# Reordering of the steady-state step on Pool, TensorE and VectorE in a hand-synchronised attention plus FFN kernel

A Trainium2 kernel in raw Bass, reviewed for correctness before it was run.

## The reference

~~~python
import numpy as np
import jax
import jax.numpy as jnp
def _softmax(x, axis=-1):
    return jax.nn.softmax(x, axis=axis)
def _gelu(x):
    return jax.nn.gelu(x, approximate=True)
def _silu(x):
    return jax.nn.silu(x)
def _sigmoid(x):
    return jax.nn.sigmoid(x)
def _layernorm(x, axis=-1, eps=1e-05):
    m = jnp.mean(x, axis=axis, keepdims=True)
    v = jnp.var(x, axis=axis, keepdims=True)
    return (x - m) / jnp.sqrt(v + eps)
def _scatter_add(tgt, idx, src, axis=0):
    return tgt.at[idx].add(src)
def _segment_sum(src, seg, n):
    return jax.ops.segment_sum(src, seg, n)
kernel_name = 'mk_seq_postln_d1_jaxref_r8_b71119'
def setup_inputs(seed: int=0):
    np.random.seed(seed)
    _w = jnp.asarray
    def _L0_attn_setup():
        import jax, jax.numpy as jnp
        import numpy as np
        HID = 128
        NH = 16
        HD = HID // NH
        RANK = 16
        B, L = (2, 256)
        key = jax.random.key(seed)
        ks = jax.random.split(key, 9)
        s = 0.02
        return {'x': jax.random.normal(ks[0], (B, L, HID), dtype=jnp.float32), 'Wq': jax.random.normal(ks[1], (HID, HID), dtype=jnp.float32) * s, 'Wk': jax.random.normal(ks[2], (HID, HID), dtype=jnp.float32) * s, 'Wv': jax.random.normal(ks[3], (HID, HID), dtype=jnp.float32) * s, 'Wg': jax.random.normal(ks[4], (HID, HID), dtype=jnp.float32) * s, 'Wgk1': jax.random.normal(ks[5], (HID, RANK), dtype=jnp.float32) * s, 'Wgk2': jax.random.normal(ks[6], (RANK, HID), dtype=jnp.float32) * s, 'bgk2': jnp.zeros((HID,), dtype=jnp.float32), 'gamma': jnp.ones((HID,), dtype=jnp.float32), 'beta': jnp.zeros((HID,), dtype=jnp.float32), 'Wout': jax.random.normal(ks[7], (HID, HID), dtype=jnp.float32) * s}
    _L0_attn_in = _L0_attn_setup()
    def _L0_ffn_setup():
        import jax, jax.numpy as jnp
        import numpy as np
        D_IN, D_HID = (128, 512)
        def _ternary(key, shape):
            return jax.random.randint(key, shape, -1, 2).astype(jnp.float32)
        def _tlin(x, w, s):
            return jnp.einsum('bsi,oi->bso', x, w) * s
        key = jax.random.key(seed)
        ks = jax.random.split(key, 12)
        inv = lambda fan: 1.0 / np.sqrt(fan).astype(np.float32)
        return {'x': jax.random.normal(ks[0], (4, 256, D_IN), dtype=jnp.float32), 'w1_w': _ternary(ks[1], (D_HID, D_IN)), 'w1_s': jax.random.uniform(ks[2], (D_HID,), dtype=jnp.float32) * inv(D_IN), 'w2_w': _ternary(ks[3], (D_HID, D_IN)), 'w2_s': jax.random.uniform(ks[4], (D_HID,), dtype=jnp.float32) * inv(D_IN), 'h1_w': _ternary(ks[5], (D_HID, D_HID)), 'h1_s': jax.random.uniform(ks[6], (D_HID,), dtype=jnp.float32) * inv(D_HID), 'h2_w': _ternary(ks[7], (D_HID, D_HID)), 'h2_s': jax.random.uniform(ks[8], (D_HID,), dtype=jnp.float32) * inv(D_HID), 'w3_w': _ternary(ks[9], (D_IN, D_HID)), 'w3_s': jax.random.uniform(ks[10], (D_IN,), dtype=jnp.float32) * inv(D_HID)}
    _L0_ffn_in = _L0_ffn_setup()
    _d = {'L0_attn_x': _L0_attn_in['x'], 'L0_attn_Wq': _L0_attn_in['Wq'], 'L0_attn_Wk': _L0_attn_in['Wk'], 'L0_attn_Wv': _L0_attn_in['Wv'], 'L0_attn_Wg': _L0_attn_in['Wg'], 'L0_attn_Wgk1': _L0_attn_in['Wgk1'], 'L0_attn_Wgk2': _L0_attn_in['Wgk2'], 'L0_attn_bgk2': _L0_attn_in['bgk2'], 'L0_attn_gamma': _L0_attn_in['gamma'], 'L0_attn_beta': _L0_attn_in['beta'], 'L0_attn_Wout': _L0_attn_in['Wout'], 'L0_ffn_w1_w': _L0_ffn_in['w1_w'], 'L0_ffn_w1_s': _L0_ffn_in['w1_s'], 'L0_ffn_w2_w': _L0_ffn_in['w2_w'], 'L0_ffn_w2_s': _L0_ffn_in['w2_s'], 'L0_ffn_h1_w': _L0_ffn_in['h1_w'], 'L0_ffn_h1_s': _L0_ffn_in['h1_s'], 'L0_ffn_h2_w': _L0_ffn_in['h2_w'], 'L0_ffn_h2_s': _L0_ffn_in['h2_s'], 'L0_ffn_w3_w': _L0_ffn_in['w3_w'], 'L0_ffn_w3_s': _L0_ffn_in['w3_s']}
    _x0 = _d['L0_attn_x']
    _d['L0_attn_x'] = jax.random.normal(jax.random.fold_in(jax.random.key(seed), 1), (4, 512, 128), dtype=_x0.dtype)
    del _x0
    return _d
def reference(L0_attn_x, L0_attn_Wq, L0_attn_Wk, L0_attn_Wv, L0_attn_Wg, L0_attn_Wgk1, L0_attn_Wgk2, L0_attn_bgk2, L0_attn_gamma, L0_attn_beta, L0_attn_Wout, L0_ffn_w1_w, L0_ffn_w1_s, L0_ffn_w2_w, L0_ffn_w2_s, L0_ffn_h1_w, L0_ffn_h1_s, L0_ffn_h2_w, L0_ffn_h2_s, L0_ffn_w3_w, L0_ffn_w3_s):
    def _L0_attn_ref(x, Wq, Wk, Wv, Wg, Wgk1, Wgk2, bgk2, gamma, beta, Wout):
        import jax, jax.numpy as jnp
        import numpy as np
        HID = 128
        NH = 16
        HD = HID // NH
        RANK = 16
        B, L = (2, 256)
        Bb, Ll, Hid = x.shape
        H, Dh = (NH, HD)
        q = (x @ Wq).reshape(Bb, Ll, H, Dh)
        k = (x @ Wk).reshape(Bb, Ll, H, Dh)
        v = (x @ Wv).reshape(Bb, Ll, H, Dh)
        gk = (jax.nn.log_sigmoid(x @ Wgk1 @ Wgk2 + bgk2) / 16.0).reshape(Bb, Ll, H, Dh)
        qT = jnp.transpose(q, (1, 0, 2, 3))
        kT = jnp.transpose(k, (1, 0, 2, 3))
        vT = jnp.transpose(v, (1, 0, 2, 3))
        gT = jnp.transpose(gk, (1, 0, 2, 3))
        def step(state, inp):
            qt, kt, vt, gt = inp
            gate = jnp.exp(gt)
            state = state * gate[..., None] + vt[..., None] * kt[..., None, :]
            out_t = jnp.einsum('bhvk,bhk->bhv', state, qt)
            return (state, out_t)
        state0 = jnp.zeros((Bb, H, Dh, Dh), dtype=x.dtype)
        _, outs = jax.lax.scan(step, state0, (qT, kT, vT, gT))
        out = jnp.transpose(outs, (1, 0, 2, 3)).reshape(Bb, Ll, Hid)
        mu = out.mean(-1, keepdims=True)
        var = out.var(-1, keepdims=True)
        out = (out - mu) / jnp.sqrt(var + 1e-05) * gamma + beta
        out = out * jax.nn.silu(x @ Wg)
        return out @ Wout
    def _L0_ffn_ref(x, w1_w, w1_s, w2_w, w2_s, h1_w, h1_s, h2_w, h2_s, w3_w, w3_s):
        import jax, jax.numpy as jnp
        import numpy as np
        D_IN, D_HID = (128, 512)
        def _ternary(key, shape):
            return jax.random.randint(key, shape, -1, 2).astype(jnp.float32)
        def _tlin(x, w, s):
            return jnp.einsum('bsi,oi->bso', x, w) * s
        h = jax.nn.silu(_tlin(x, w1_w, w1_s)) * _tlin(x, w2_w, w2_s)
        h = jax.nn.gelu(_tlin(h, h1_w, h1_s), approximate=False)
        h = jax.nn.gelu(_tlin(h, h2_w, h2_s), approximate=False)
        return _tlin(h, w3_w, w3_s)
    x = L0_attn_x
    x = _layernorm(x + _L0_attn_ref(x, L0_attn_Wq, L0_attn_Wk, L0_attn_Wv, L0_attn_Wg, L0_attn_Wgk1, L0_attn_Wgk2, L0_attn_bgk2, L0_attn_gamma, L0_attn_beta, L0_attn_Wout), axis=-1)
    x = _layernorm(x + _L0_ffn_ref(x, L0_ffn_w1_w, L0_ffn_w1_s, L0_ffn_w2_w, L0_ffn_w2_s, L0_ffn_h1_w, L0_ffn_h1_s, L0_ffn_h2_w, L0_ffn_h2_s, L0_ffn_w3_w, L0_ffn_w3_s), axis=-1)
    return x
_drawn_inputs = setup_inputs
def setup_inputs(seed=0):
    import zlib
    import numpy as np
    out = dict(_drawn_inputs(seed))
    spreads = {'L0_attn_bgk2': (0.0, 2.0), 'L0_attn_gamma': (1.0, 0.6), 'L0_attn_beta': (0.0, 2.0)}
    factors = {'L0_attn_Wgk1': 64.0,
     'L0_attn_Wgk2': 64.0,
     'L0_ffn_w1_w': 8.0,
     'L0_ffn_w1_s': 8.0,
     'L0_ffn_w2_w': 8.0,
     'L0_ffn_w2_s': 8.0,
     'L0_ffn_h1_w': 8.0,
     'L0_ffn_h1_s': 8.0,
     'L0_ffn_h2_w': 8.0,
     'L0_ffn_h2_s': 8.0,
     'L0_ffn_w3_w': 8.0,
     'L0_ffn_w3_s': 8.0}
    for name, (base, spread) in spreads.items():
        noise = np.random.default_rng([zlib.crc32(name.encode()), seed]).standard_normal(out[name].shape)
        drawn = base * np.exp(spread * noise) if base else spread * noise
        out[name] = jnp.asarray(drawn.astype(out[name].dtype))
    for name, factor in factors.items():
        out[name] = (out[name] * factor).astype(out[name].dtype)
    return out
~~~

## The kernel before

This version passed the check below.

Parts that the change does not touch are left out, as marked.

~~~python
from contextlib import ExitStack
import concourse.bass as bass
from concourse import mybir
P = 128
F32 = mybir.dt.float32
F32R = mybir.dt.float32r
ALU = mybir.AluOpType
ACT = mybir.ActivationFunctionType
EPS = 1e-5
GATE_SCALE = 1.0 / 16.0
SILU_SET, GELU_SET = "silu_and_others", "gelu_and_others"
def gla_ffn_kernel(nc, x, xT0, proj, gk1T, gk2, bias, cols, Wout, w12T, hT, w3T, w3s, out):
    B, L, HID = x.shape
    RANK = gk1T.shape[0]
    D_HID = w12T.shape[2]
    HEADS = 16
    DH = HID // HEADS
    TILES = L // P
    OB = D_HID // P
    HALF = P // 2
    assert HID == P and L == 512 and DH == 8 and OB == 4
    with ExitStack() as ctx:
        def sb(name, shape, dt=F32):
            return ctx.enter_context(nc.sbuf_tensor(name, shape, dt))
        def sem(name):
            return ctx.enter_context(nc.semaphore(name))
# ... lines 27 to 30 left out
        ROW = L * 4
# ... lines 32 to 53 left out
        VECS = 4 * OB + 3
# ... lines 55 to 75 left out
        q_swap = nc.dram_tensor("q_swap", [2, B - 1, HALF, L], F32).ap()
# ... lines 77 to 95 left out
        SLOTS = 3
# ... lines 97 to 104 left out
        A = [ctx.enter_context(nc.psum_tensor(f"att{i}", [P, L], F32)) for i in range(4)]
        F = [ctx.enter_context(nc.psum_tensor(f"ffn{i}", [P, L], F32)) for i in range(4)]
# ... lines 107 to 202 left out
        e_minus_ready = sem("e_minus_ready")
        e_shift_ready = sem("e_shift_ready")
        w3_tok_loaded = sem("w3_tok_loaded")
        w3_scaled = sem("w3_scaled")
# ... lines 207 to 224 left out
        WG = len(weight_groups)
        ALL_BLOCKS = [(layer, o) for layer in range(3) for o in range(OB)]
        ON_POOL = [(0, 0), (0, 1), (0, 2), (1, 0), (1, 1)]
        ON_DVE = [(0, 3), (1, 2), (1, 3), (2, 1), (2, 0), (2, 2), (2, 3)]
# ... lines 229 to 243 left out
        LAST_HID = (A[2], A[3], A[1], A[0])
        X_BANK = (None, F[0], F[1], F[2])
        Z_BANK = (A[3], F[3], F[0], F[1])
        KV_BANKS = ((A[1], A[2]), (F[3], F[2]), (F[3], F[2]), (F[3], F[2]))
        Q_BANK = (A[0], F[0], F[0], A[1])
        G_BANK = (F[1], F[0], F[2], F[3])
# ... lines 250 to 292 left out
        def _(pool):
# ... lines 294 to 320 left out
                            pool.wait_ge(uT_ready, DH * b)
                    pool.wait_ge(kv_copied, 2 * b + j // 2 + 1)
                    k_b = kv_tok[:, b, j, 0:HID].rearrange("p (h k) -> p k h", k=DH)
                    v_b = kv_tok[:, b, j, HID:2 * HID].rearrange("p (h v) -> p h v", v=DH)
                    nc.gpsimd.tensor_tensor(
                        u_tok[:, j].rearrange("p k (h v) -> p k h v", v=DH),
                        v_b.unsqueeze(1).to_broadcast([P, DH, HEADS, DH]),
                        k_b.unsqueeze(3).to_broadcast([P, DH, HEADS, DH]), ALU.mult).then_inc(u_ready, 1)
            def sum_over_k(b, ks):
                for k in ks:
                    pool.wait_ge(y_ready, DH * b + k + 1)
                    if k == 1:
                        if not (isinstance(b, int) and b == 0):
                            pool.wait_ge(oT_ready, b)
                        first = y[:, 0]
                    else:
                        pool.wait_ge(summed, (DH - 3) * b + k - 1)
                        first = o_acc[:]
                    nc.gpsimd.tensor_tensor(o_acc[:], first, y[:, k % 4], ALU.add).then_inc(summed, 1)
            def rstd_of(b, var, var_ready, rstd, rstd_ready):
                pool.wait_ge(var_ready, b + 1)
                nc.gpsimd.tensor_tensor(rstd[:], var[:], half_neg[:], ALU.pow).then_inc(rstd_ready, 1)
            def o_rstd_of(b):
                rstd_of(b, o_var, o_var_ready, o_rstd, o_rstd_ready)
            def r_rstd_of(b):
                rstd_of(b, r_var, r_var_ready, r_rstd, r_rstd_ready)
            def e_rstd_of(b):
                pool.wait_ge(out_ready, TILES * b + 1)
                rstd_of(b, e_var, e_var_ready, e_rstd, e_rstd_ready)
                pool.wait_ge(e_rstd_ready, b + 1)
                pool.wait_ge(e_minus_ready, b + 1)
                nc.gpsimd.tensor_tensor(e_shift[:], e_minus[:], e_rstd[:], ALU.mult).then_inc(e_shift_ready, 1)
            def rest(b, layer, o):
                if layer == 0:
                    pool.wait_ge(f1_hi_ready, OB * b + o + 1)
                    pool.wait_ge(f1_ready, OB * b + o + 1)
                else:
                    pool.wait_ge(gelu_ready, 2 * OB * b + OB * (layer - 1) + o + 1)
                hi, lo = hidden[layer]
                nc.gpsimd.tensor_tensor(lo[:, o], full_block(layer, o), hi[:, o].bitcast(F32),
                                        ALU.subtract).then_inc(pool_rested, 1)
            def weight_lo(n):
                raw, hi, lo, (raw_loaded, hi_loaded) = weight_groups[n]
                pool.wait_ge(raw_loaded, 16)
                pool.wait_ge(hi_loaded, 16)
                nc.gpsimd.tensor_tensor(lo, raw, hi.bitcast(F32), ALU.subtract).then_inc(wT_lo_ready, 1)
            def first_layer(b, follows):
                rest(b, 0, 0)
                rest(b, 0, 1)
                rest(b, 0, 2)
                if follows:
                    sum_over_k(b + 1, (1, 2))
            def attention_end(a, tiles, last_tiles):
                o_rstd_of(a)
                if a >= 2:
                    e_rstd_of(a - 2)
                outer_products(a + 1, tiles)
                r_rstd_of(a)
                outer_products(a + 1, last_tiles)
            def ffn_middle(b, follows):
                sum_over_k(b + 1, range(3, DH - 2))
                rest(b, 1, 0)
                rest(b, 1, 1)
                if follows:
                    outer_products(b + 2, (0, 1))
            pool.dma_start(w12_hi[:], w12T).then_inc(w12_hi_loaded, 16)
            pool.dma_start(h_hi[:, 0], hT[:, 0]).then_inc(h1_hi_loaded, 16)
            pool.dma_start(h_hi[:, 1], hT[:, 1]).then_inc(h2_hi_loaded, 16)
            pool.dma_start(w3_hi[:], w3T).then_inc(w3_hi_loaded, 16)
            weight_lo(0)
            weight_lo(1)
            sum_over_k(0, (1,))
            weight_lo(2)
            sum_over_k(0, (2,))
            weight_lo(3)
            sum_over_k(0, (3, 4, 5))
            weight_lo(4)
            weight_lo(5)
            pool.wait_ge(o_ready, 1)
            outer_products(1, (0,))
            attention_end(0, (1, 2), (3,))
            first_layer(0, True)
            ffn_middle(0, True)
            attention_end(1, (2,), (3,))
            first_layer(1, True)
            ffn_middle(1, True)
            attention_end(2, (2,), (3,))
            first_layer(2, True)
            ffn_middle(2, False)
            attention_end(B - 1, (), ())
            first_layer(B - 1, False)
            pool.wait_ge(w3_tok_loaded, 32)
            nc.gpsimd.tensor_tensor(w3_tok[:], w3_tok[:], w3_row[:].unsqueeze(1).to_broadcast([P, OB, HID]),
                                    ALU.mult).then_inc(w3_scaled, 1)
            e_rstd_of(B - 2)
            for j in range(TILES):
                col = slice(j, j + 1)
                pool.wait_ge(e_var_ready, B + j)
                nc.gpsimd.tensor_tensor(e_rstd[:, col], e_var[:, col], half_neg[:, col],
                                        ALU.pow).then_inc(e_rstd_ready, 1)
                if j < TILES - 1:
                    pool.wait_ge(e_rstd_ready, B + j)
                    pool.wait_ge(e_minus_ready, B + j)
                    pool.wait_ge(out_ready, TILES * (B - 1) + 1)
                    nc.gpsimd.tensor_tensor(e_shift[:, col], e_minus[:, col], e_rstd[:, col],
                                            ALU.mult).then_inc(e_shift_ready, 1)
        @block.tensor
        def _(pe):
            def three_passes(ps, wh, wl, mh, ml, start=True, stop=True, before_lo=None):
                nc.tensor.matmul(ps, wh, mh, start=start, stop=False)
                nc.tensor.matmul(ps, wl, mh, start=False, stop=False)
                if before_lo is not None:
                    pe.wait_ge(*before_lo)
                return nc.tensor.matmul(ps, wh, ml, start=False, stop=stop)
# ... lines 435 to 539 left out
            def transpose_x2(b):
# ... lines 541 to 543 left out
                last.then_inc(x2T_ready, 1)
            def bank_read(b, layer, o):
                if layer == 0:
                    pe.wait_ge(f1_ready, OB * b + o + 1)
                else:
                    pe.wait_ge(gelu_ready, 2 * OB * b + OB * (layer - 1) + o + 1)
                if (layer, o) not in ON_POOL:
                    pe.wait_ge(*rested(b, layer, o))
            def ffn_in(b, o, with_lo):
                if o == 0:
                    pe.wait_ge(x2_hi_ready, b + 1)
                    if isinstance(b, int) and b == 0:
                        pe.wait_ge(beta_part_added, 2)
                if o == 1 and isinstance(b, int) and b == 0:
                    pe.wait_ge(beta_part_added, B)
                if o == 1:
                    pe.wait_ge(yT_ready, b + 1)
                if o >= 2:
                    pe.wait_ge(silu_a_ready, OB * b + o - 1)
                for n, ready in ((0, a_ready), (1, b_ready)):
                    bank = F[(2 * o + n) % 4]
                    if n == 1 and o >= 2:
                        bank_read(b, 0, o - 2)
                    nc.tensor.matmul(bank[:], w12_hi[:, n, tile(o)], x2_hi[:], start=True, stop=False)
                    if with_lo:
                        nc.tensor.matmul(bank[:], w12_lo[:, n, tile(o)], x2_hi[:], start=False, stop=False)
                    if o == 0 and n == 0:
                        pe.wait_ge(x2_lo_ready, b + 1)
                    nc.tensor.matmul(bank[:], w12_hi[:, n, tile(o)], x2_lo[:], start=False,
                                     stop=True).then_inc(ready, 1)
            def ffn_hidden(b, layer, o, with_lo):
                src_hi = hidden[layer - 1][0]
                bank = out_bank(layer, o)
                if layer == 1 and o in (0, 2):
                    pe.wait_ge(silu_a_ready, OB * b + OB - 1 + o // 2)
                elif layer == 1:
                    bank_read(b, 0, OB - 2 + o // 2)
                else:
                    bank_read(b, 1, LAYER_2_BANK[o])
                for c in range(OB):
                    if layer == 1:
                        pe.wait_ge(f1_hi_ready, OB * b + c + 1)
                    else:
                        pe.wait_ge(gelu_hi_ready, 2 * OB * b + c + 1)
                    nc.tensor.matmul(bank[:], h_hi[:, layer - 1, c, tile(o)], src_hi[:, c],
                                     start=(c == 0), stop=False)
                    if with_lo:
                        nc.tensor.matmul(bank[:], h_lo[:, layer - 1, c, tile(o)], src_hi[:, c],
                                         start=False, stop=False)
            def ffn_hidden_rest(b, layer, o):
                for c in range(OB):
                    pe.wait_ge(*rested(b, layer - 1, c))
                    last = nc.tensor.matmul(out_bank(layer, o)[:], h_hi[:, layer - 1, c, tile(o)],
                                            hidden[layer - 1][1][:, c], start=False, stop=(c == OB - 1))
                last.then_inc(hid_ready, 1)
            def ffn_out_hi(b, with_lo):
                bank_read(b, 2, 1)
                for c in range(OB):
                    pe.wait_ge(gelu_hi_ready, 2 * OB * b + OB + c + 1)
                    nc.tensor.matmul(W3_BANK[:], w3_hi[:, c], f1_hi[:, c], start=(c == 0), stop=False)
                    if with_lo:
                        nc.tensor.matmul(W3_BANK[:], w3_lo[:, c], f1_hi[:, c], start=False, stop=False)
            def ffn_out_rest(b):
                for c in range(OB):
                    pe.wait_ge(*rested(b, 2, c))
                    last = nc.tensor.matmul(W3_BANK[:], w3_hi[:, c], f1_lo[:, c], start=False, stop=(c == OB - 1))
                last.then_inc(w3_ready, 1)
            def last_hidden_1(with_lo):
                b = B - 1
                pe.wait_ge(o_stats_ready, TILES * B)
                pe.wait_ge(gated, B)
                pe.wait_ge(x2_lo_ready, B)
                pe.wait_ge(e_sum_ready, B)
                def hi(c, o):
                    nc.tensor.matmul(LAST_HID[o][:], h_hi[:, 0, c, tile(o)], f1_hi[:, c], start=(c == 0), stop=False)
                    if with_lo:
                        nc.tensor.matmul(LAST_HID[o][:], h_lo[:, 0, c, tile(o)], f1_hi[:, c], start=False, stop=False)
                for c in range(OB - 1):
                    pe.wait_ge(f1_hi_ready, OB * b + c + 1)
                    for o in range(OB):
                        hi(c, o)
                pe.wait_ge(last_f1_hi_ready, 1)
                for o in range(OB):
                    hi(OB - 1, o)
                    for c in range(OB):
                        pe.wait_ge(*rested(b, 0, c))
                        mm = nc.tensor.matmul(LAST_HID[o][:], h_hi[:, 0, c, tile(o)], f1_lo[:, c], start=False,
                                              stop=(c == OB - 1))
                    mm.then_inc(hid_ready, 1)
            def last_hidden_2(with_lo):
                b = B - 1
                pe.wait_ge(f1_ready, OB * B)
                pe.wait_ge(*rested(b, 0, OB - 1))
                def hi(o):
                    for c in range(OB):
                        pe.wait_ge(gelu_hi_ready, 2 * OB * b + c + 1)
                        nc.tensor.matmul(F[o][:], h_hi[:, 1, c, tile(o)], f2_hi[:, c], start=(c == 0), stop=False)
                        if with_lo:
                            nc.tensor.matmul(F[o][:], h_lo[:, 1, c, tile(o)], f2_hi[:, c], start=False, stop=False)
                def lo(o):
                    for c in range(OB):
                        pe.wait_ge(last_rested, c + 1)
                        mm = nc.tensor.matmul(F[o][:], h_hi[:, 1, c, tile(o)], f2_lo[:, c], start=False,
                                              stop=(c == OB - 1))
                    mm.then_inc(hid_ready, 1)
                hi(0)
                hi(1)
                lo(0)
                hi(2)
                lo(1)
                hi(3)
                lo(2)
                lo(3)
            def last_out():
                pe.wait_ge(w3_scaled, 1)
                for j in range(TILES):
                    for c in range(OB):
                        pe.wait_ge(last_f_ready, c + 1)
                        mm = nc.tensor.matmul(A[j][:, 0:P], last_f[:, c, tile(j)], w3_tok[:, c], start=(c == 0),
                                              stop=(c == OB - 1))
                    mm.then_inc(w3_ready, 1)
            def transpose_y(b):
                pe.wait_ge(yT_ready, b + 2)
                for j in range(TILES):
                    last = nc.tensor.transpose(Y_BANK[:, tile(j)], yT[:, tile(j)], ident[:])
                last.then_inc(y_tok_ready, 1)
            def count_lo():
                pe.wait_ge(lo_any_ready, 1)
                pe.wait_ge(q_lo_ready, B)
                for n in range(WG):
                    last = nc.tensor.matmul(A[1][0:1, 0:1], lo_any[:, n:n + 1], ones[:], start=(n == 0),
                                            stop=(n == WG - 1))
                last.then_inc(lo_count_ready, 1)
            def first_layer(b, f, with_lo, follows):
                if follows:
                    transpose_u(b + 1, 0)
                    transpose_u(b + 1, 1)
                    replicate_q(b + 1, 0)
                ffn_in(b, 0, with_lo)
                ffn_in(b, 1, with_lo)
                if f is not None:
                    transpose_y(f)
                ffn_in(b, 2, with_lo)
                if follows:
                    transpose_u(b + 1, 2)
                ffn_in(b, 3, with_lo)
                if follows:
                    replicate_q(b + 1, 1)
                    replicate_q(b + 1, 2)
                    transpose_u(b + 1, 3)
            def step(a, f, with_lo, follows):
                transpose_u(a, 4)
                ffn_hidden(f, 1, 0, with_lo)
                replicate_q(a, 3)
                ffn_hidden_rest(f, 1, 0)
                transpose_u(a, 5)
                replicate_q(a, 4)
                ffn_hidden(f, 1, 1, with_lo)
                transpose_u(a, 6)
                replicate_q(a, 5)
                ffn_hidden_rest(f, 1, 1)
                transpose_u(a, 7)
                replicate_q(a, 6)
                ffn_hidden(f, 1, 2, with_lo)
                replicate_q(a, 7)
                ffn_hidden_rest(f, 1, 2)
                ffn_hidden(f, 1, 3, with_lo)
                ffn_hidden_rest(f, 1, 3)
                ffn_hidden(f, 2, 0, with_lo)
                center_o(a)
                transpose_o(a)
                ffn_hidden(f, 2, 1, with_lo)
                project_out(a)
                ffn_hidden_rest(f, 2, 0)
                ffn_hidden_rest(f, 2, 1)
                ffn_hidden(f, 2, 2, with_lo)
                ffn_hidden_rest(f, 2, 2)
                ffn_hidden(f, 2, 3, with_lo)
                ffn_hidden_rest(f, 2, 3)
                ffn_out_hi(f, with_lo)
                transpose_x2(a)
                ffn_out_rest(f)
                first_layer(a, f, with_lo, follows)
            def rows(with_lo):
                transpose_x2(0)
                first_layer(0, None, with_lo, True)
                with pe.Fori(0, B - 2) as i:
                    step(i + 1, i, with_lo, True)
                step(B - 1, B - 2, with_lo, False)
                last_hidden_1(with_lo)
                last_hidden_2(with_lo)
                last_out()
            pe.wait_ge(gk_loaded, 48)
            nc.tensor.matmul(A[3][:, P:2 * P], wgk1T[:], wgk2[:], start=True, stop=True).then_inc(gk12_ready, 1)
            project_kv(0)
            project_z(0)
            project_q(0)
            pe.wait_ge(consts_ready, 1)
            transpose_x(1)
            transpose_u(0, 0)
            transpose_u(0, 1)
            pe.wait_ge(rep_ready, 1)
            replicate_q(0, 0)
            replicate_q(0, 1)
            transpose_x(2)
            project_z(1)
            transpose_u(0, 2)
            replicate_q(0, 2)
            transpose_x(3)
            for k in range(3, DH):
                transpose_u(0, k)
                replicate_q(0, k)
                if k == 3:
                    project_z(2)
                elif k == 4:
                    project_z(3)
                elif k == 5:
                    project_kv(1)
                elif k == 6:
                    project_q(1)
            project_kv(2)
            project_q(2)
            project_g(0)
            project_kv(3)
            project_q(3)
            transpose_o(0)
            center_o(0)
            project_g(1)
            project_beta(0)
            project_out(0)
            count_lo()
            project_g(2)
            project_beta(1)
            project_g(3)
            project_beta(2)
            project_beta(3)
            pe.wait_ge(lo_flag_ready, 1)
            exact = pe.value_load(lo_flag[0:1, 0:1], min_val=0, max_val=1)
            with pe.If(exact):
                rows(False)
# ... lines 784 to 786 left out
        def _(act):
# ... lines 788 to 855 left out
            def out_normalise(b):
                act.wait_ge(e_rstd_ready, b + 1)
                act.wait_ge(e_shift_ready, b + 1)
                for j in range(TILES):
                    nc.scalar.activation(out_tok[:, b, j], out_tok[:, b, j], ACT.Identity, scale=e_rstd[:, j:j + 1],
# ... lines 861 to 977 left out
            for j in range(TILES - 1):
                act.wait_ge(e_rstd_ready, B + j)
                act.wait_ge(e_shift_ready, B + j)
                nc.scalar.activation(out_tok[:, last, j], out_tok[:, last, j], ACT.Identity,
                                     scale=e_rstd[:, j:j + 1], bias=e_shift[:, j:j + 1]).then_inc(out_ready, 1)
        @block.vector
        def _(dve):
# ... lines 985 to 1044 left out
            def normalise(dst, dst_ready, bank, mv, rstd):
                for j in range(TILES):
                    nc.vector.tensor_scalar(dst[:, j], bank[:, tile(j)], mv[:, j, 0:1], rstd[:, j:j + 1],
                                            ALU.subtract, ALU.mult).then_inc(dst_ready, 1)
            def o_token_stats(b):
                dve.wait_ge(oT_ready, b + 1)
                token_stats(b, A[2], o_stats, o_stats_ready)
            def o_mean_and_variance(b):
                mean_and_variance(b, o_stats, o_stats_ready, o_mv, o_mv_ready, o_var, o_var_ready)
            def add_beta_part(b):
# ... lines 1055 to 1096 left out
                    dve.wait_ge(f1_hi_ready, OB * b + o + 1)
                else:
                    dve.wait_ge(gelu_ready, 2 * OB * b + OB * (layer - 1) + o + 1)
                hi, lo = hidden[layer]
                nc.vector.tensor_tensor(lo[:, o], full_block(layer, o), hi[:, o].bitcast(F32),
                                        ALU.subtract).then_inc(dve_rested, 1)
            def add_x2(b):
                dve.wait_ge(y_tok_ready, b + 1)
                dve.wait_ge(x2_kept, b + 1)
                nc.vector.tensor_tensor(out_tok[:, b].rearrange("p j c -> p (j c)"), Y_BANK[:],
                                        x_tok[:, b].rearrange("p j c -> p (j c)"), ALU.add).then_inc(e_sum_ready, 1)
            def e_statistics(b):
                dve.wait_ge(e_sum_ready, b + 2)
                dve.sem_inc(stats_seen, 1)
                token_stats(b, out_tok[:, b].rearrange("p j c -> p (j c)"), e_stats, e_stats_ready)
            def e_mean_and_variance(b):
                mean_and_variance(b, e_stats, e_stats_ready, e_mv, e_mv_ready, e_var, e_var_ready)
                nc.vector.tensor_scalar(e_minus[:], e_mv[:, :, 0], -1.0, 1.0, ALU.mult,
                                        ALU.mult).then_inc(e_minus_ready, 1)
            def flag_lo():
                dve.wait_ge(lo_count_ready, 1)
                nc.vector.tensor_scalar(lo_flag[:], A[1][0:1, 0:1], 0.0, 1.0, ALU.is_equal,
                                        ALU.mult).then_inc(lo_flag_ready, 1)
                dve.wait_ge(lo_flag_ready, 1)
            def first_layer(b, f, follows):
                ffn_product(b, 0)
                ffn_product(b, 1)
                if f is not None:
                    add_x2(f)
                ffn_product(b, 2)
                if follows:
                    scan(b + 1, 2)
                ffn_product(b, 3)
                if follows:
                    read_out(b + 1, 1)
                rest(b, 0, 3)
                if follows:
                    scan(b + 1, 3)
                if follows:
                    read_out(b + 1, 2)
            def attention_end(a, f, e):
                scan(a, 4)
                read_out(a, 3)
                scan(a, 5)
                read_out(a, 4)
                scan(a, 6)
                read_out(a, 5)
                if e is not None:
                    e_statistics(e)
                scan(a, 7)
                read_out(a, 6)
                read_out(a, 7)
                last_sums(a)
                rest(f, 1, 2)
                apply_gate(a)
                o_token_stats(a)
                rest(f, 1, 3)
                o_mean_and_variance(a)
                if e is not None:
                    e_mean_and_variance(e)
            def make_x2(a, f):
                add_x(a)
                rest(f, 2, 1)
                rest(f, 2, 0)
                x2_normalise(a)
                rest(f, 2, 2)
                rest(f, 2, 3)
                rest_of_x2(a)
            dve.sem_inc(out_ready, 1)
            dve.sem_inc(e_sum_ready, 1)
            dve.sem_inc(yT_ready, 1)
            rest_of_x(0)
            dve.wait_ge(proj_hi_ready, 1)
            nc.vector.tensor_tensor(proj_lo[:, 0:2], proj_raw[:, 0:2], proj_hi[:, 0:2].bitcast(F32),
                                    ALU.subtract).then_inc(proj_lo_ready, 1)
            dve.wait_ge(proj_hi_ready, 2)
            nc.vector.tensor_tensor(proj_lo[:, 4], A[3][:, P:2 * P], proj_hi[:, 4].bitcast(F32),
                                    ALU.subtract).then_inc(proj_lo_ready, 1)
            dve.wait_ge(bias_hi_ready, 1)
            nc.vector.tensor_tensor(bias_lo[:], bias_row[:], bias_hi[:].bitcast(F32),
                                    ALU.subtract).then_inc(bias_lo_ready, 1)
            dve.wait_ge(proj_hi_ready, 3)
            nc.vector.tensor_tensor(proj_lo[:, 2:4], proj_raw[:, 2:4], proj_hi[:, 2:4].bitcast(F32),
                                    ALU.subtract).then_inc(proj_lo_ready, 1)
            for j in range(TILES):
                outer_product(0, j)
            log_gate(0)
            rest_of_q(0)
            rest_of_x(1)
            scan(0, 0)
            scan(0, 1)
            read_out(0, 0)
            rest_of_x(2)
            read_out(0, 1)
            scan(0, 2)
            rest_of_x(3)
            scan(0, 3)
            read_out(0, 2)
            log_gate(1)
            scan(0, 4)
            read_out(0, 3)
            scan(0, 5)
            read_out(0, 4)
            log_gate(2)
            scan(0, 6)
            read_out(0, 5)
            log_gate(3)
            scan(0, 7)
            rest_of_q(1)
            read_out(0, 6)
            read_out(0, 7)
            last_sums(0)
            rest_of_q(2)
            o_token_stats(0)
            o_mean_and_variance(0)
            apply_gate(0)
            dve.wait_ge(lo_summed, WG)
            nc.vector.tensor_scalar(lo_any[:], lo_sums[:], 0.0, 1.0, ALU.not_equal, ALU.mult).then_inc(lo_any_ready, 1)
            rest_of_q(3)
            add_beta_part(0)
            add_x(0)
            flag_lo()
            add_beta_part(1)
            x2_normalise(0)
            add_beta_part(2)
            rest_of_x2(0)
            add_beta_part(3)
            scan(1, 0)
            scan(1, 1)
            read_out(1, 0)
            first_layer(0, None, True)
            attention_end(1, 0, None)
            with dve.Fori(0, B - 2) as i:
                make_x2(i + 1, i)
                scan(i + 2, 0)
                scan(i + 2, 1)
                read_out(i + 2, 0)
                first_layer(i + 1, i, True)
                attention_end(i + 2, i + 1, i)
            make_x2(B - 1, B - 2)
            last = B - 1
            ffn_product(last, 0)
            ffn_product(last, 1)
            add_x2(B - 2)
            ffn_product(last, 2)
            dve.wait_ge(b_ready, OB * B)
            dve.wait_ge(silu_a_ready, OB * B)
            nc.vector.scalar_tensor_tensor(f1_hi[:, 3], F[3][:], scales[:, 1, 3:4], last_full[:],
                                           ALU.mult, ALU.mult).then_inc(last_f1_hi_ready, 1)
            dve.wait_ge(last_f1_hi_ready, 1)
            nc.vector.scalar_tensor_tensor(F[3][:], F[3][:], scales[:, 1, 3:4], last_full[:],
                                           ALU.mult, ALU.mult).then_inc(f1_ready, 1)
            dve.wait_ge(f1_ready, OB * B)
            nc.vector.tensor_tensor(f1_lo[:, 3], F[3][:], f1_hi[:, 3].bitcast(F32),
                                    ALU.subtract).then_inc(dve_rested, 1)
            e_statistics(B - 2)
            e_mean_and_variance(B - 2)
            for o in range(OB):
                dve.wait_ge(gelu_ready, 2 * OB * last + o + 1)
                nc.vector.tensor_tensor(f2_lo[:, o], LAST_HID[o][:], f2_hi[:, o].bitcast(F32),
                                        ALU.subtract).then_inc(last_rested, 1)
            for j in range(TILES):
                col = slice(j, j + 1)
                seen = TILES * last + j + 1
                dve.wait_ge(w3_ready, B + j)
                nc.vector.tensor_tensor(out_tok[:, last, j], A[j][:, 0:P], x2[:, j], ALU.add).then_inc(e_sum_ready, 1)
                dve.wait_ge(e_sum_ready, B + 1 + j)
                nc.vector.bn_stats(e_stats[:, j], out_tok[:, last, j]).then_inc(e_stats_ready, 1)
                dve.wait_ge(e_stats_ready, seen)
                nc.vector.bn_aggr(e_mv[:, j], e_stats[:, j]).then_inc(e_mv_ready, 1)
                dve.wait_ge(e_mv_ready, seen)
                nc.vector.tensor_tensor(e_var[:, col], e_mv[:, col, 1], eps[:, col], ALU.add).then_inc(e_var_ready, 1)
                if j < TILES - 1:
                    nc.vector.tensor_scalar(e_minus[:, col], e_mv[:, col, 0], -1.0, 1.0, ALU.mult,
                                            ALU.mult).then_inc(e_minus_ready, 1)
            dve.wait_ge(e_rstd_ready, B + TILES - 1)
            nc.vector.tensor_scalar(out_tok[:, last, 3], out_tok[:, last, 3], e_mv[:, 3, 0:1], e_rstd[:, 3:4],
                                    ALU.subtract, ALU.mult).then_inc(last_out_ready, 1)
def laid_out(inputs):
    import numpy as np
    get = {k.split("_", 1)[1]: np.asarray(v) for k, v in inputs.items()}
    D_HID, HID = get["ffn_w1_w"].shape
    OB = D_HID // HID
    x = get["attn_x"]
    channels = np.arange(HID).reshape(16, 2, HID // 32).transpose(1, 0, 2).reshape(HID)
    proj = np.stack([get["attn_Wk"], get["attn_Wv"], get["attn_Wq"][:, channels], get["attn_Wg"]], axis=1)
    cols = [get[f"ffn_{n}"].reshape(OB, HID) for n in ("w1_s", "w2_s", "h1_s", "h2_s")]
    cols += [get[n].reshape(1, HID) for n in ("ffn_w3_s", "attn_gamma", "attn_beta")]
    hT = [get[f"ffn_{n}"].T.reshape(OB, HID, D_HID) for n in ("h1_w", "h2_w")]
    laid = {
        "x": x, "xT0": x[0].T, "proj": proj, "gk1T": get["attn_Wgk1"].T, "gk2": get["attn_Wgk2"],
        "bias": get["attn_bgk2"].reshape(1, HID), "cols": np.concatenate(cols, axis=0).T,
        "wout": get["attn_Wout"], "w12T": np.stack([get["ffn_w1_w"].T, get["ffn_w2_w"].T], axis=1),
        "hT": np.stack(hT, axis=0).transpose(2, 0, 1, 3),
        "w3T": get["ffn_w3_w"].T.reshape(OB, HID, HID).transpose(1, 0, 2),
        "w3s": np.repeat(get["ffn_w3_s"].reshape(1, HID), HID, axis=0),
    }
    return {f"in_{n}": np.ascontiguousarray(a) for n, a in laid.items()}
def kernel(**inputs):
    import concourse.bacc as bacc
    from concourse.bass_utils import run_bass_kernel_spmd
    nc = bacc.Bacc("TRN2", target_bir_lowering=False, num_devices=1)
    arrays = laid_out(inputs)
    args = [nc.dram_tensor(n, a.shape, mybir.dt.from_np(a.dtype), kind="ExternalInput").ap()
            for n, a in arrays.items()]
    out = nc.dram_tensor("out_0", inputs['L0_attn_x'].shape, F32, kind="ExternalOutput").ap()
    gla_ffn_kernel(nc, *args, out)
    r = run_bass_kernel_spmd(nc, [arrays], core_ids=[0])
    return r.results[0]["out_0"]
~~~

## The change

The change shortens the critical path of each row's step. Pool now finishes the attention row's `r_rstd_of` and outer products before it computes the older row's output rstd and shift. TensorE transposes o before centring it, spreads the four blocks of `ffn_out_hi` around `transpose_x2`, and starts the next row's first u transpose before `ffn_out_rest`. VectorE takes o's statistics before the gate. One explicit wait on `e_shift_ready` protects the e buffers in the tail, where the old Pool order used to do so.

~~~diff
--- before.py
+++ after.py
@@ -371,13 +371,13 @@
                 if follows:
                     sum_over_k(b + 1, (1, 2))
             def attention_end(a, tiles, last_tiles):
                 o_rstd_of(a)
-                if a >= 2:
-                    e_rstd_of(a - 2)
                 outer_products(a + 1, tiles)
                 r_rstd_of(a)
                 outer_products(a + 1, last_tiles)
+                if a >= 2:
+                    e_rstd_of(a - 2)
             def ffn_middle(b, follows):
                 sum_over_k(b + 1, range(3, DH - 2))
                 rest(b, 1, 0)
                 rest(b, 1, 1)
@@ -595,11 +595,12 @@
                     pe.wait_ge(*rested(b, layer - 1, c))
                     last = nc.tensor.matmul(out_bank(layer, o)[:], h_hi[:, layer - 1, c, tile(o)],
                                             hidden[layer - 1][1][:, c], start=False, stop=(c == OB - 1))
                 last.then_inc(hid_ready, 1)
-            def ffn_out_hi(b, with_lo):
-                bank_read(b, 2, 1)
-                for c in range(OB):
+            def ffn_out_hi(b, blocks, with_lo):
+                if 0 in blocks:
+                    bank_read(b, 2, 1)
+                for c in blocks:
                     pe.wait_ge(gelu_hi_ready, 2 * OB * b + OB + c + 1)
                     nc.tensor.matmul(W3_BANK[:], w3_hi[:, c], f1_hi[:, c], start=(c == 0), stop=False)
                     if with_lo:
                         nc.tensor.matmul(W3_BANK[:], w3_lo[:, c], f1_hi[:, c], start=False, stop=False)
@@ -675,9 +676,8 @@
                                             stop=(n == WG - 1))
                 last.then_inc(lo_count_ready, 1)
             def first_layer(b, f, with_lo, follows):
                 if follows:
-                    transpose_u(b + 1, 0)
                     transpose_u(b + 1, 1)
                     replicate_q(b + 1, 0)
                 ffn_in(b, 0, with_lo)
                 ffn_in(b, 1, with_lo)
@@ -709,24 +709,28 @@
                 ffn_hidden_rest(f, 1, 2)
                 ffn_hidden(f, 1, 3, with_lo)
                 ffn_hidden_rest(f, 1, 3)
                 ffn_hidden(f, 2, 0, with_lo)
+                transpose_o(a)
                 center_o(a)
-                transpose_o(a)
                 ffn_hidden(f, 2, 1, with_lo)
                 project_out(a)
                 ffn_hidden_rest(f, 2, 0)
                 ffn_hidden_rest(f, 2, 1)
                 ffn_hidden(f, 2, 2, with_lo)
                 ffn_hidden_rest(f, 2, 2)
                 ffn_hidden(f, 2, 3, with_lo)
                 ffn_hidden_rest(f, 2, 3)
-                ffn_out_hi(f, with_lo)
+                ffn_out_hi(f, (0, 1), with_lo)
                 transpose_x2(a)
+                ffn_out_hi(f, (2, 3), with_lo)
+                if follows:
+                    transpose_u(a + 1, 0)
                 ffn_out_rest(f)
                 first_layer(a, f, with_lo, follows)
             def rows(with_lo):
                 transpose_x2(0)
+                transpose_u(1, 0)
                 first_layer(0, None, with_lo, True)
                 with pe.Fori(0, B - 2) as i:
                     step(i + 1, i, with_lo, True)
                 step(B - 1, B - 2, with_lo, False)
@@ -1147,12 +1151,12 @@
                 read_out(a, 6)
                 read_out(a, 7)
                 last_sums(a)
                 rest(f, 1, 2)
+                o_token_stats(a)
+                o_mean_and_variance(a)
                 apply_gate(a)
-                o_token_stats(a)
                 rest(f, 1, 3)
-                o_mean_and_variance(a)
                 if e is not None:
                     e_mean_and_variance(e)
             def make_x2(a, f):
                 add_x(a)
@@ -1249,8 +1253,9 @@
             dve.wait_ge(f1_ready, OB * B)
             nc.vector.tensor_tensor(f1_lo[:, 3], F[3][:], f1_hi[:, 3].bitcast(F32),
                                     ALU.subtract).then_inc(dve_rested, 1)
             e_statistics(B - 2)
+            dve.wait_ge(e_shift_ready, B - 2)
             e_mean_and_variance(B - 2)
             for o in range(OB):
                 dve.wait_ge(gelu_ready, 2 * OB * last + o + 1)
                 nc.vector.tensor_tensor(f2_lo[:, o], LAST_HID[o][:], f2_hi[:, o].bitcast(F32),
~~~

## The check

The check is the build for the chip, then a run in the instruction-level simulator with its race detector on. The run must end, and the outputs must be finite and agree with the reference within bounds. The ways it can end:

A. it passes
B. a data race: two accesses to the same memory (SBUF, PSUM or DRAM) that nothing orders, a PSUM bank conflict among them
C. a semaphore race: a wait that different increments can meet, or an increment or clear that is not ordered with a wait and can change what the wait sees
D. deadlock or hang: instructions wait on each other for ever, whether the build finds the cycle, the simulator stops, or the run times out
E. NaN or inf turns up in an output or on the way
F. wrong values: finite, but they differ from the reference by more than the check allows
G. a read of memory that was never written or still holds another tile's data, or an access out of bounds
H. the build refuses the kernel: no space, an operand or instruction that the hardware rules do not allow, or a check of the builder such as low-precision accumulation
I. the chip stops the program with an error

## The review, before the run

Every arithmetic operation is kept, and W3_BANK still accumulates c = 0..3 hi and then lo. The risk lies only in lost ordering edges and new wait cycles.

**e_var, e_minus, e_rstd, e_shift (highest risk).** `e_rstd_of(a-2)` no longer precedes `r_rstd_of(a)`, so `r_rstd_ready` no longer tells VectorE that Pool has read e_var and e_minus.
- In the loop, `e_mean_and_variance(1)` runs at the end of `attention_end(3,2,1)`. Before it, `read_out(3,4)` reuses y slot 0 and `last_sums(3)` needs the partial sums; these depend on `summed` above 15.
- Pool issues `sum_over_k(3, (1, 2))` in `first_layer(2)`, after `e_rstd_of(0)`. The write after read is therefore still ordered.
- In the tail no such chain remains. The new `dve.wait_ge(e_shift_ready, B - 2)` asks for 2, which is exactly rows 0 and 1. Row 2's increment needs e_var from behind this wait, so nothing else can meet it.
- ACT's reads of e_rstd and e_shift stay guarded by `pool.wait_ge(out_ready, TILES * b + 1)`.

**Cycle through ACT.** `out_normalise(a-2)` now waits until Pool has passed `r_rstd_of(a)`. ACT's sequence is not shown, but the old version bounds it.
- The old e_shift already needed `e_mean_and_variance`, hence `rest(f,1,3)`, hence all layer-1 gelus of f. `out_normalise` therefore sits after those gelus.
- From there r_var(a) needs `project_out(a)`, which TensorE issues before `ffn_hidden_rest(f,2,0)`, and `add_x(a)`. No layer-2 gelu is needed.
- A hang would need ACT to take a hidden part in `add_x` or the r statistics.

**Tail wait.** Pool reaches `e_rstd_of(1)` after `r_rstd_of(3)`. It needs out_ready 5 and e_var_ready 2, both produced before VectorE's new wait. There is no cycle.

**transpose_o before center_o.** The prologue already runs this order with the matching VectorE order, while the old loop ran the reverse. Each helper must therefore carry its own o_ready wait.
- `pool.wait_ge(oT_ready, b)` no longer covers center_o's read of o. However, `sum_over_k(a+1, (1, 2))` follows `r_rstd_of(a)`, which depends on project_out(a), gated(a) and center_o(a).
- `ffn_hidden(f,2,1)` may wait for `rest(f,1,3)`, behind apply_gate as before. center_o is issued before that matmul, so progress holds.
- `last_hidden_1` waits on both o_stats_ready and gated, so the swap on VectorE loses nothing there.

**ffn_out_hi split.** `bank_read(b, 2, 1)` still comes before c = 0, with start only at c == 0. The transposes between the parts use attention banks, and one already sat inside this open group before. `transpose_x2` needs x2, which follows `rest(f,2,1)` and `rest(f,2,0)` on VectorE and nothing later on TensorE.

**transpose_u(a+1,0) before ffn_out_rest.** It needs all four u tiles; Pool's last is issued after `r_rstd_of(a)`, independent of ffn_out_rest.
- Its bank could be the one holding r. `transpose_x2` has waited for every x2 tile by then, so `normalise` has finished reading it. The o and centred banks were read earlier still in VectorE order.
- If it shares the x2T bank, it must already carry a wait, because the old code also issued it before `ffn_in` waited for x2_hi. That wait could only close a cycle if ACT evacuated yT before x2_hi, while `ffn_in` asks for x2_hi at o == 0 and yT at o == 1.

**Counts.** u(1,0) is in `rows`, u(2,0) and u(3,0) are in the two trips, and none is in the last step (`if follows`). uT_ready keeps its order 0..7 per row. The ON_DVE order of `rest` calls is unchanged, so `rested` values hold.

Shapes, dtypes, SBUF space and initialised reads are untouched.

The place that deserves the least trust is ACT's unseen position of `out_normalise` against the later e_shift, followed by the unseen bank choice in `transpose_u`.

A 86%, B 5%, C 2%, D 5%, E 0.5%, F 0.5%, G 0.5%, H 0.3%, I 0.2%.

Forecast: A.

## The result

The version passed the check. It also gave the right result on a Trainium2 chip.

## An earlier try

An earlier version of this change failed with a data race:

~~~text
RaceCondition: Single-core race (core 0)
WRITE(e_var) without proper synchronization with prior op READ(e_var) which is Pool instruction #84, but this WRITE is only synchronized with Pool instructions through #83.
Prior Instruction I-344 :  PL TensorTensor wait:S[e_var_ready]>=2 out=[dt.float32@e_rstd_set:[[4, 128], [1, 4]]] in=[dt.float32@e_var_set:[[4, 128], [1, 4]], dt.float32@half_neg_set:[[4, 128], [1, 4]]] op=AluOpType.pow  update:S[e_rstd_ready]++1
Current Instruction I-3422 : DVE TensorTensor wait:S[e_mv_ready]>=12 out=[dt.float32@e_var_set:[[4, 128], [1, 4]]] in=[dt.float32@e_mv_set+1:[[8, 128], [2, 4]], dt.float32@eps_set:[[4, 128], [1, 4]]] op=AluOpType.add  update:S[e_var_ready]++1
~~~

From that version to this one:

~~~diff
--- before.py
+++ after.py
@@ -1248,18 +1248,19 @@
             nc.vector.scalar_tensor_tensor(f1_hi[:, 3], F[3][:], scales[:, 1, 3:4], last_full[:],
                                            ALU.mult, ALU.mult).then_inc(last_f1_hi_ready, 1)
             dve.wait_ge(last_f1_hi_ready, 1)
             nc.vector.scalar_tensor_tensor(F[3][:], F[3][:], scales[:, 1, 3:4], last_full[:],
                                            ALU.mult, ALU.mult).then_inc(f1_ready, 1)
             dve.wait_ge(f1_ready, OB * B)
             nc.vector.tensor_tensor(f1_lo[:, 3], F[3][:], f1_hi[:, 3].bitcast(F32),
                                     ALU.subtract).then_inc(dve_rested, 1)
             e_statistics(B - 2)
+            dve.wait_ge(e_shift_ready, B - 2)
             e_mean_and_variance(B - 2)
             for o in range(OB):
                 dve.wait_ge(gelu_ready, 2 * OB * last + o + 1)
                 nc.vector.tensor_tensor(f2_lo[:, o], LAST_HID[o][:], f2_hi[:, o].bitcast(F32),
                                         ALU.subtract).then_inc(last_rested, 1)
             for j in range(TILES):
                 col = slice(j, j + 1)
                 seen = TILES * last + j + 1
                 dve.wait_ge(w3_ready, B + j)
~~~

## Which parts matter

Each of these was run through the same check:

- the change without its part at lines 375 to 376 (from `if a >= 2:`) of the kernel before: failed with a data race ("RaceCondition: Single-core race (core 0) / WRITE(e_rstd) without proper synchronization with prior op READ(e_rstd) which is Pool instruction #68, but this WRITE is only synchronized with Pool instructions through #67. / Prior Instruction I-303 :  PL TensorTensor wait:S[e_minus_ready]>=1 out=[dt.float32@e_shift_set:[[4, 128], [1, 4]]] in=[dt.float32@e_minus_set:[[4, 128], [1, 4]], dt.float32@e_rstd_set:[[4, 128], [1, 4]]] op=AluOpType.mult  update:S[e_shift_ready]++1")
- the change without its part at lines 1151 to 1253 (from `apply_gate(a)`) of the kernel before: failed with a data race ("RaceCondition: Single-core race (core 0) / WRITE(e_var) without proper synchronization with prior op READ(e_var) which is Pool instruction #84, but this WRITE is only synchronized with Pool instructions through #83. / Prior Instruction I-344 :  PL TensorTensor wait:S[e_var_ready]>=2 out=[dt.float32@e_rstd_set:[[4, 128], [1, 4]]] in=[dt.float32@e_var_set:[[4, 128], [1, 4]], dt.float32@half_neg_set:[[4, 128], [1, 4]]] op=AluOpType.pow  update:S[e_rstd_ready]++1")

## Why

The place that decides is VectorE's write of `e_var` in the tail. An earlier try differed from this version by one line, `dve.wait_ge(e_shift_ready, B - 2)`, and failed there with a data race.

The tool text names the row. The VectorE write waits on `e_mv_ready` >= 12, which is three rows of TILES = 4, so it is `e_mean_and_variance(2)`. The Pool read waits on `e_var_ready` >= 2, and `rstd_of` waits for b + 1, so it is `e_rstd_of(1)`.

The number #83 shows what VectorE knew. `attention_end(B - 1, (), ())` issues no outer products, so leaving waits uncounted, #82 is `o_rstd_of(3)`, #83 is `r_rstd_of(3)` and #84 is the `pow` of `e_rstd_of(1)`. The other failing run agrees with this count:
- Its #66, #67 and #68 are the first three instructions of `attention_end(2, (2,), (3,))`: o_rstd, `pow` and the multiply of row 0.
- From #66 in the earlier try's order come six instructions of `attention_end` to #71, five of `first_layer(2, True)` to #76 and five of `ffn_middle(2, False)` to #81.

VectorE was thus ordered behind Pool exactly up to the reciprocal deviation for x2. In the old order `e_rstd_of(1)` came before that instruction and was covered for free. Moving it behind `r_rstd_of(a)` removed the cover.

The new wait restores it. `e_shift_ready` rises at the multiply, which follows the `pow`, so one wait orders Pool's reads of both `e_var` and `e_minus`. A wait on `e_rstd_ready` would have left the multiply's read of `e_minus` open (not run). The value is 2, for rows 0 and 1. A value of 3 would hang: VectorE would wait for row 2's `e_shift`, which Pool makes from the `e_var` that VectorE writes after the wait (not run).

The run without the part at lines 1151 to 1253 lacks both VectorE's swap and the wait, and fails with the same race. Set beside the earlier try, which had the swap, it shows that without the wait the race comes with the swap or without it. No run has the wait without the swap.

The run without the deletion at lines 375 to 376 fails on `e_rstd`. The insertion below stays in, so this reading has Pool call `e_rstd_of(a - 2)` twice. The second `pow` would then overwrite `e_rstd` with no wait for the first multiply; its `out_ready` >= 1 is met by `dve.sem_inc(out_ready, 1)`. The writing instruction is not printed, so this is inferred. That run tests a half-made move, not the old order.

Inside VectorE's loop no new wait was needed. Before it writes row 1's `e_var`, `last_sums(3)` comes first in `attention_end(3, 2, 1)`. Pool's sums for row 3 are #75 to #79, after the multiply of row 0 at #71. The wait inside `last_sums` is in left-out lines; the pass agrees with it.

On TensorE, `ffn_out_hi` keeps `start=(c == 0)` and the order of c. Each row issues `transpose_u` 0 to 7 once and in order, because the hoisted call is in `rows` and in `step` under `if follows`.

The evidence does not isolate TensorE's reorderings. ACT's order and the banks of `transpose_u` are in left-out lines, and only the pass and the right result on the chip speak for them. The run also takes one side of `pe.If(exact)`, so the other side's schedule was not exercised by that run.

## On a chip

This version did give the right result on a Trainium2 chip, but that speaks for the timings met there and not for others. The check counts a PSUM bank conflict as a data race, but it speaks for the side of `pe.If(exact)` that ran. The Trainium skill's page "PSUM — Partial Sum Buffer" says the hardware does not arbitrate there: it raises an error, and colliding reads can return wrong data, so the waits have to hold under every timing.

## The review in hindsight

The forecast was right, and the step that decided it was the first one. The review saw that moving `e_rstd_of(a-2)` behind `r_rstd_of(a)` means "`r_rstd_ready` no longer tells VectorE that Pool has read e_var and e_minus". It then said "In the tail no such chain remains" and closed the gap with the new wait. The earlier try's race is that gap, on that buffer and in that row, with VectorE ordered only through the instruction that counts out as `r_rstd_of(3)`.

It also separated the loop from the tail, where a reader might have asked for a second wait or trusted both. The value of the wait was checked both ways: 2 covers rows 0 and 1, and row 2's increment lies behind the wait.

Its doubts about ACT's place for `out_normalise` and the bank of `transpose_u` rested on left-out lines and were given as doubts. No run tests those two apart.

## What to carry to other kernels

When a step is moved later on one engine, list the semaphores of the steps it now follows. Another engine's wait on one of those may have been the only thing that ordered a reuse of the moved step's inputs, as `r_rstd_ready` was for `e_var` here. Check loop and tail separately, since the loop may keep a second chain that the tail lacks. Check that the new wait covers every reader of each reused buffer, that no other increment can meet its count, and that the count does not depend on work behind the wait.
